# A change to a kernel

A Trainium2 kernel in raw Bass. Each change is traced through the code before it is run; then its result is given, and at the end why.

## The inputs

From the reference program:

~~~python
kernel_name = 'mk_hybrid_d1_jaxref_r4_faa3c6'
~~~

The reference program's inputs, by name, type and shape:

~~~text
L0_attn_a_x: float32 [4, 1024, 256]
L0_attn_a_Wq: float32 [256, 256]
L0_attn_a_Wk: float32 [256, 256]
L0_attn_a_Wv: float32 [256, 256]
L0_attn_a_Wbeta: float32 [256, 16]
L0_attn_a_Wg: float32 [256, 256]
L0_attn_a_Wout: float32 [256, 256]
L0_attn_a_ln_g: float32 [256]
L0_attn_a_ln_b: float32 [256]
L0_attn_b_w_q: float32 [256, 256]
L0_attn_b_b_q: float32 [256]
L0_attn_b_w_k: float32 [256, 256]
L0_attn_b_b_k: float32 [256]
L0_attn_b_w_v: float32 [256, 256]
L0_attn_b_b_v: float32 [256]
L0_attn_b_w_out: float32 [256, 256]
L0_attn_b_b_out: float32 [256]
L0_ffn_wf: float32 [256, 256]
L0_ffn_uf: float32 [256, 256]
L0_ffn_bf: float32 [256]
L0_ffn_wi: float32 [256, 256]
L0_ffn_ui: float32 [256, 256]
L0_ffn_bi: float32 [256]
L0_ffn_wc: float32 [256, 256]
L0_ffn_uc: float32 [256, 256]
L0_ffn_bc: float32 [256]
L0_ffn_wo: float32 [256, 256]
L0_ffn_uo: float32 [256, 256]
L0_ffn_bo: float32 [256]
L0_ffn_in_c: float32 [256]
~~~

## The kernel

This version passes the check below. Parts that the changes do not touch are left out, as marked.

~~~python
from contextlib import ExitStack
import concourse.bass as bass
from concourse import mybir
F32 = mybir.dt.float32
ALU = mybir.AluOpType
ACT = mybir.ActivationFunctionType
AX = mybir.AxisListType
B, S, HID, NH, D = 4, 1024, 256, 16, 16
P = 128
NC = S // P
KT = HID // P
TOK = B * P
HALF = 64
SUB = 32
NS = P // SUB
COL = SUB + 1
ND = D // 2 + 1
NI = D // 2
U = ND * NI
MIR = (ND - 2) * NI
PAIRS = U + MIR
# ... lines 22 to 24 left out
EPS = 1e-5
# ... lines 26 to 32 stand in the diff
        self.mv = sb(f"{name}_mv", [P, B, 2])
        self.rs = sb(f"{name}_rs", [P, B])
        self.last = sb(f"{name}_last", [P, 1])
# ... lines 36 to 39 left out
        self.rstd_done = sem(f"{name}_rstd_done")
        self.norm_done = sem(f"{name}_norm_done")
def wait(e, sem, count):
    if not isinstance(count, int) or count > 0:
        e.wait_ge(sem, count)
def block_kernel(nc, x, wqkvg, wbeta, wout, cols, rows, wx, wc, wattn, ident_d, out):
    rs_d = nc.dram_tensor("scan_in_dram", [NC, 2, 4, B, HID, HALF], F32, kind="Internal").ap()
# ... lines 47 to 49 left out
    vs_d = nc.dram_tensor("values_dram", [B, S, HID], F32, kind="Internal").ap()
# ... lines 51 to 54 left out
    vs_m = vs_d.rearrange("b (m p) d -> m p b d", p=P)
# ... lines 56 to 58 left out
    with ExitStack() as ctx:
        def sb(name, shape):
            return ctx.enter_context(nc.sbuf_tensor(name, shape, F32))
        def psum(name, shape):
            return ctx.enter_context(nc.psum_tensor(name, shape, F32))
        def sem(name):
            return ctx.enter_context(nc.semaphore(name))
        w_qkvg = sb("w_qkvg", [P, KT, 4 * HID])
        w_beta = sb("w_beta", [P, KT, NH])
        w_out = sb("w_out", [P, KT, HID])
        col = sb("col", [P, 18])
        hcol = sb("hcol", [P, 8])
        row = sb("row", [1, 2 * HID + P])
        w_x = sb("w_x", [P, KT, 4 * HID])
        w_c = sb("w_c", [P, KT, 4 * HID])
        w_g = sb("w_g", [P, KT, HID])
# ... lines 75 to 85 stand in the diff
        sq = sb("sq", [P, 2, 2 * HID])
# ... lines 87 to 95 left out
        st = sb("st", [P, 2, PAIRS, COL])
        ob = sb("ob", [P, 2, D, HALF])
        oH = sb("oH", [P, 2, KT, TOK])
        nrm = sb("nrm", [P, B, HID])
# ... lines 100 to 102 left out
        n2T = sb("n2T", [P, KT, TOK])
        n3T = sb("n3T", [P, KT, TOK])
# ... lines 105 to 110 stand in the diff
            "p (b j d) -> p b j d", b=B, j=NC)
        flat = dec[:, :, :, :].rearrange("p a b c -> p (a b c)")
        prob = flat[:, 0:S]
# ... lines 114 to 121 stand in the diff
        rq = sb("rq", [P, B])
        PB = psum("PB", [P, 2, 512])
        QB = psum("QB", [P, 2, 512])
        FB = psum("FB", [P, 2, 512])
# ... lines 126 to 129 left out
        ln_3 = LayerNorm(sb, sem, "ln_3")
        w_loaded = sem("w_loaded")
        const_set = sem("const_set")
        dve_const = sem("dve_const")
# ... lines 134 to 136 left out
        qk_mm = sem("qk_mm")
        sq_done = sem("sq_done")
        qk_copied = sem("qk_copied")
# ... lines 140 to 163 left out
        prod_done = sem("prod_done")
# ... lines 165 to 178 left out
        n2T_copied = sem("n2T_copied")
        cell_mm = sem("cell_mm")
        cell_act = sem("cell_act")
# ... lines 182 to 187 stand in the diff
        v_stored = sem("v_stored")
        n3t_done = sem("n3t_done")
        n3T_copied = sem("n3T_copied")
        wb_mm = sem("wb_mm")
        wb_done = sem("wb_done")
# ... lines 193 to 195 left out
        xa_loaded = sem("xa_loaded")
# ... lines 197 to 207 left out
        pt_act = sem("pt_act")
# ... lines 209 to 218 stand in the diff
                def call(step, *args):
# ... lines 220 to 237 left out
        def _(sp):
# ... lines 239 to 248 left out
            def after(*waits):
                waits = [(w, n if isinstance(n, int) else sp.snap(n)) for w, n in waits]
                if not all(isinstance(n, int) for _, n in waits):
                    sp.wait_ge(w_loaded, NW * DMA)
                for w, n in waits:
                    wait(sp, w, n)
# ... lines 255 to 261 left out
            def spill_item(m, j):
                after((staged, NITEM * m + j + 1))
                for hf in range(2):
                    dst = rs_d[m, hf, j // 2].rearrange("b f t -> f b t")[(j % 2) * P:(j % 2 + 1) * P]
                    src = stage[:, j % SLOTS, :].rearrange("p (b s t) -> p s b t", b=B, s=2)[:, hf]
                    sp.dma_start(dst, src).then_inc(spilled[j % SLOTS], DMA)
            def load_lay(m, hf):
                after(*((sp_, 4 * DMA * (m + 1)) for sp_ in spilled))
                src = rs_d[m, hf].rearrange("w b (h i) t -> (b h) w (i t)", h=NH)
                dst = lay[:, hf].rearrange("p w i t -> p w (i t)")
                n = D * HALF
                sp.dma_start(dst[0:64], src).then_inc(lay_loaded[hf], DMA)
                sp.dma_start(dst[64:128, :, 0:n // 2], src[:, :, n // 2:n]).then_inc(lay_loaded[hf], DMA)
                sp.dma_start(dst[64:128, :, n // 2:n], src[:, :, 0:n // 2]).then_inc(lay_loaded[hf], DMA)
            def spill_sums(m, hf):
                after((sum_copied, NS * m + 2 * hf + 2))
                t = slice(hf * HALF, (hf + 1) * HALF)
                sp.dma_start(os_m[m, 0][:, :, t], ob[0:64, hf]).then_inc(ob_spilled[hf], DMA)
                sp.dma_start(os_m[m, 1][:, 8:16, t], ob[64:128, hf, 0:8]).then_inc(ob_spilled[hf], DMA)
                sp.dma_start(os_m[m, 1][:, 0:8, t], ob[64:128, hf, 8:16]).then_inc(ob_spilled[hf], DMA)
# ... lines 282 to 288 stand in the diff
                                     os_f[m, a][ft * P:(ft + 1) * P]).then_inc(o_loaded, DMA)
            def load_gate(m):
                after((gate_spilled, 2 * DMA * (m + 1)))
                sp.dma_start(gl[:, :, :].rearrange("p k t -> p (k t)"), gs_d[m]).then_inc(gl_loaded, DMA)
            def load_xa(m):
                after((x2_stored, DMA * m))
                sp.dma_start(xr[:, :, :], x_m[m]).then_inc(xr_loaded, DMA)
            def store_xa(m):
                store_x(m, x2_m[m])
            def store_x(M, dst):
# ... lines 299 to 306 stand in the diff
                    sp.dma_start(ks_m[m, ft], n3T[:, ft, :].rearrange("p (b t) -> p b t", b=B)).then_inc(n3T_free, DMA)
            def one(i, pre, main, post, keys_):
# ... lines 309 to 319 stand in the diff
                main(spill_sums, 0)
# ... lines 321 to 361 left out
        def _(gp):
            def consts():
                gp.memset(eps4[:, :], EPS).then_inc(const_set, 1)
                gp.memset(mhalf[:, :], -0.5).then_inc(const_set, 1)
                gp.memset(dec[:, :, :, 0:1], 0.0).then_inc(const_set, 1)
                gp.memset(st[:, 0, :, 0:1], 0.0).then_inc(const_set, 1)
                gp.memset(ob[:, :, D - 1, :], 0.0).then_inc(const_set, 1)
                gp.memset(n3T[:, :, 0:1], 0.0).then_inc(n3T_free, 2 * DMA)
                gp.wait_ge(const_set, 5)
            def rstd(L, M):
# ... lines 372 to 384 stand in the diff
            def gating(m):
                gp.wait_ge(gl_loaded, DMA * (m + 1))
                for ft in range(KT):
                    gp.wait_ge(og_done, 2 * m + ft + 1)
                    gp.tensor_tensor(ogT[:, ft], ogT[:, ft], gl[:, ft], ALU.mult).then_inc(gated, 1)
# ... lines 390 to 402 left out
            def chunk_b(c):
                rstd(ln_2, NC + c)
                gp.wait_ge(xa_copied, c + 1)
                add_mlp(NC + c)
# ... lines 407 to 421 stand in the diff
            with gp.Fori(1, NC) as c:
                chunk_b(c)
        @block.scalar
        def _(act):
            def copy(dst, src, scale=1.0, bias=0.0):
                return act.activation(dst, src, ACT.Identity, scale=scale, bias=bias)
# ... lines 428 to 468 left out
            def scale_o(m):
                for ft in range(KT):
                    act.wait_ge(onT_done, 2 * m + ft + 1)
                    wait(act, y_mm, 2 * m)
                    copy(ogT[:, ft, :], QB[:, ft, :], scale=hcol[:, ft:ft + 1],
                         bias=hcol[:, 2 + ft:3 + ft]).then_inc(og_done, 1)
            def copy_n2T(M):
                for ft in range(KT):
                    act.wait_ge(n2t_done, 2 * M + ft + 1)
                    wait(act, h_mm, 2 * M)
# ... lines 479 to 508 stand in the diff
                pre(copy_qk, 1)
                pre(copy_qk, 2)
                pre(copy_qk, 3)
                pre(beta_tanh)
# ... lines 513 to 518 stand in the diff
                pre(gate_tanh, 0)
# ... lines 520 to 531 left out
                post(cell, 0)
                post(cell, 1)
                main(sums, 2)
# ... lines 535 to 540 stand in the diff
                    attn_weights()
            def softmax(c, b):
                n = 4 * c + b
                act.wait_ge(bias_done, n + 1)
                wait(act, pt_mm, 2 * n)
                act.activation(prob, JB[:, :, :].rearrange("p a n -> p (a n)"), ACT.Exp, scale=SCALE,
                               bias=mx[:, b % 2, 2:3], accum_out=mx[:, b % 2, 3:4]).then_inc(exp_done, 1)
            def copy_prob(c, b):
                n = 4 * c + b
# ... lines 550 to 560 stand in the diff
                    wait(act, score_mm, 4 * c)
                    copy(qT[:, et, :], PB[:, et, :], bias=q_bias[:, et:et + 1]).then_inc(q_copied, 1)
            def copy_xa(M):
                act.wait_ge(x3_done, 4 * (M - NC + 1))
                act.wait_ge(x2_stored, DMA * M)
                copy(xr[:, :, :], xa[:, :, :]).then_inc(xa_copied, 1)
            def chunk_b(c, mlp_of, last=False):
# ... lines 568 to 592 stand in the diff
            chunk_b(0, no_mlp)
            with act.Fori(1, NC - 1) as c:
                chunk_b(c, mlp_before(c))
            chunk_b(NC - 1, mlp_before(NC - 1), last=True)
            copy_xa(2 * NC - 1)
# ... lines 598 to 603 stand in the diff
            def mm(dst, lhsT, rhs, start, stop):
                return pe.matmul(dst, lhsT, rhs, start=start, stop=stop, skip_group_check=True)
            def turn_tiles(bank, src, ft):
                for b in range(B):
                    i = pe.transpose(bank[:, b * P:(b + 1) * P], src[:, b, ft * P:(ft + 1) * P], ident[:, :])
                return i
            def turn_x(m):
                pe.wait_ge(ln_x.norm_done, 4 * (m + 1))
# ... lines 612 to 626 stand in the diff
                        i = mm(PB[:, 0, b * NH:(b + 1) * NH], xnT[:, k, b * P:(b + 1) * P], w_beta[:, k, :],
                               b == 0 and k == 0, k == KT - 1)
                i.then_inc(beta_mm, 1)
            def project_t(m, n, ft, done):
                if n == 2 and ft == 0:
                    pe.wait_ge(qk_copied, 4 * m + 4)
# ... lines 633 to 654 left out
            def attn_weights():
# ... lines 656 to 670 left out
                i.then_inc(wb_mm, 1)
                for k in range(KT):
                    i = mm(QB[0:1, 0, 16:17], col[:, BQ + k:BQ + k + 1], col[:, BK + k:BK + k + 1], False, k == KT - 1)
                i.then_inc(wb_mm, 1)
# ... lines 675 to 703 stand in the diff
                                             oH[:, 0, ft, b * P:(b + 1) * P], ident[:, :])
                    i.then_inc(oT_done, 1)
            def turn_on(m):
                pe.wait_ge(ln_o.norm_done, 4 * (m + 1))
                for ft in range(KT):
                    turn_tiles(QB[:, ft, :], nrm, ft).then_inc(onT_done, 1)
# ... lines 710 to 717 left out
            def turn_n2(M):
                pe.wait_ge(ln_2.norm_done, 4 * (M + 1))
                for ft in range(KT):
                    turn_tiles(QB[:, ft, :], nrm, ft).then_inc(n2t_done, 1)
# ... lines 722 to 770 stand in the diff
                pre(turn_qk, 3)
                pre(turn_qk, 4)
# ... lines 773 to 779 stand in the diff
                post(cell_c, 1)
                main(sum_j, 2, 2)
                post(cell_x, 2)
                main(sum_j, 2, 3)
# ... lines 784 to 791 stand in the diff
                n = 4 * c + b
                wait(pe, exp_done, n)
                if isinstance(c, int) and c == 0:
# ... lines 795 to 802 left out
            def turn_prob(c, b):
                n = 4 * c + b
                pe.wait_ge(exp_done, n + 1)
                for j in range(2):
                    wait(pe, (pt_act, pt_dve)[j], n)
                    if b == 0:
                        pe.wait_ge(q_copied, 2 * (c + 1))
                        pe.wait_ge(rq_done, c + 1)
                    for t in range(4):
                        i = pe.transpose(PB[:, j, t * P:(t + 1) * P], prob[:, (4 * j + t) * P:(4 * j + t + 1) * P],
                                         ident[:, :])
                    i.then_inc(pt_mm, 1)
            def attend(c, b):
# ... lines 816 to 844 stand in the diff
                wait(pe, pt_dve, 4 * c)
                for et in range(KT):
                    for k in range(KT):
                        i = mm(PB[:, et, :], w_g[:, k, et * P:(et + 1) * P], xq[:, k, :], k == 0, k == KT - 1)
                    i.then_inc(q_mm, 1)
                pe.wait_ge(q_copied, 2 * c + 1)
                for b in range(B):
                    for k in range(KT):
# ... lines 853 to 895 stand in the diff
            pe.wait_ge(n3T_copied, 2 * NC)
            queries(0)
# ... lines 898 to 901 left out
            chunk_b(NC - 1, mlp_before(NC - 1), last=True)
            pe.wait_ge(x3_done, 4 * NC)
# ... lines 904 to 911 stand in the diff
                if isinstance(M, int) or not lag:
                    wait(dve, L.norm_done, 4 * M)
                else:
                    dve.wait_ge(prod_done, 2 * NS * (M + lag))
                for b in range(B):
                    ready(b)
                    dve.bn_stats(L.stats[:, b, :], src(b)).then_inc(L.stat_done, 1)
# ... lines 919 to 932 left out
            def consts():
                dve.wait_ge(w_loaded, NW * DMA)
                dve.tensor_scalar(hcol[:, 0:4], col[:, LNG:LNG + 4], 0.5, None, ALU.mult).then_inc(dve_const, 1)
                dve.tensor_scalar(hcol[:, 4:8], col[:, BF:BF + 4], 0.5, None, ALU.mult).then_inc(dve_const, 1)
                dve.tensor_scalar(w_c[:, :, :], w_c[:, :, :], 0.5, None, ALU.mult).then_inc(dve_const, 1)
# ... lines 938 to 946 stand in the diff
                norm_apply(ln_x, m, tile(xin), tile(xin))
            def square_sums(m, b):
                dve.wait_ge(sq_done, 4 * m + b + 1)
                wait(dve, ssmax_done, m)
                dve.tensor_reduce(ss[:, b * 32:(b + 1) * 32], sq[:, b % 2, :].rearrange("p (h i) -> p h i", i=D),
                                  AX.X, ALU.add).then_inc(ss_done, 1)
# ... lines 953 to 1007 left out
            def outputs(m, s, mirror):
                q, q_sh = views(Q_, s)
                if not mirror:
                    dve.wait_ge(carried, NS * m + s + 1)
                    v = pairs_out(st, s % 2, 0, ND)
                    dve.tensor_tensor(v, v, q_sh(0, ND), ALU.mult).then_inc(prod_done, 1)
                else:
                    v = pairs_out(st, s % 2, U, ND - 2)
                    dve.tensor_tensor(v, v, q(1, ND - 1), ALU.mult).then_inc(prod_done, 1)
            def o_tile(b):
                return QB[:, b // 2, (b % 2) * HID:(b % 2 + 1) * HID]
            def o_stats(m):
# ... lines 1020 to 1026 stand in the diff
                for j in range(2):
                    dve.wait_ge(y_mm, 2 * m + j + 1)
                    v = xr[:, 2 * j:2 * j + 2, :].rearrange("p b d -> p (b d)")
                    dve.tensor_tensor(v, v, QB[:, j, :], ALU.add).then_inc(x1_done, 1)
            def n2_stats(m):
                norm_stats(ln_2, m, tile(xr), lambda b: dve.wait_ge(x1_done, 2 * m + b // 2 + 1))
            def n2_norm(m):
# ... lines 1034 to 1052 stand in the diff
                dve.wait_ge(n2t_done, 2 * (m + 1))
                norm_apply(ln_3, m, tile(xr), tile(nrm))
            def one(i, pre, main, post, keys_):
# ... lines 1056 to 1101 left out
                post(cell, 2)
                main(scan, 3, True)
                main(carry, 3)
# ... lines 1105 to 1113 stand in the diff
                dve.wait_ge(score_mm, n + 1)
                wait(dve, recip_done, n - 1)
                dve.tensor_reduce(m_[:, 0:1], JB[:, :, :], AX.XY, ALU.max).then_inc(max_done, 1)
                dve.wait_ge(max_done, n + 1)
                dve.tensor_tensor(m_[:, 1:2], m_[:, 0:1], rq[:, b:b + 1], ALU.add).then_inc(bias_step, 1)
                dve.wait_ge(bias_step, 2 * n + 1)
                dve.tensor_tensor(m_[:, 1:2], rq[:, b:b + 1], m_[:, 1:2], ALU.subtract).then_inc(bias_step, 1)
                dve.wait_ge(bias_step, 2 * n + 2)
                dve.tensor_scalar(m_[:, 2:3], m_[:, 1:2], SCALE, None, ALU.mult).then_inc(bias_done, 1)
            def copy_prob(c, b):
                n = 4 * c + b
# ... lines 1125 to 1143 stand in the diff
                dve.tensor_copy(rq[:, :], PB[:, 0, 0:B]).then_inc(rq_done, 1)
                dve.wait_ge(rq_done, c + 1)
            def xa_stats(M):
                norm_stats(ln_2, M, tile(xa), lambda b: dve.wait_ge(x3_done, 4 * (M - NC) + b + 1))
            def xa_norm(M):
# ... lines 1149 to 1181 stand in the diff
            row_max(0, 0)
# ... lines 1183 to 1185 left out
            chunk_b(NC - 1, mlp_before(NC - 1), last=True)
            xa_stats(2 * NC - 1)
# ... lines 1188 to 1193 stand in the diff
def pair_views(lay, hf, w, t):
    return lambda d0, nd: _lay_view(lay, hf, w, t, [[0, nd if d0 == 0 else nd - d0], [HALF, NI], [1, SUB]], 0)
def shifted_views(lay, hf, w, t):
    return lambda d0, nd: _lay_view(lay, hf, w, t, [[HALF, nd if d0 == 0 else nd - d0], [HALF, NI], [1, SUB]], d0)
def pairs_out(buf, par, at, nd):
    return buf[:, par, at:at + nd * NI, 1:COL].rearrange("p (d i) t -> p d i t", i=NI)
# ... lines 1200 to 1227 left out
~~~

## The check

Each version is built for the chip and then run in the instruction-level simulator with its race detector on. The run must end, and the outputs must be finite and agree with the reference within bounds. A version can fail by a data race, a semaphore race, a deadlock, NaN or inf, wrong values, a read of memory that it has not written, or a refusal by the build. The simulator fills memory that was never written with NaN and refuses most reads of bytes that still belong to an earlier tile.

## Change 1, to the kernel above

~~~diff
--- before.py
+++ after.py
@@ -26,7 +26,7 @@
 SCALE = 1.0 / 16.0
 (LNG, LNB, BF, BI, BC, INC, BQ, BK, BV) = range(0, 18, 2)
 DMA = 16
-PARTS = 4
+PARTS = (0, 3, 6, 8, 12)
 class LayerNorm:
     def __init__(self, sb, sem, name):
         self.stats = sb(f"{name}_stats", [P, B, 6])
@@ -75,11 +75,12 @@
         w_vo = sb("w_vo", [P, KT, HID])
         q_bias = sb("q_bias", [P, 2 * KT])
         qk_const = sb("qk_const", [1, 1])
-        y_bias = sb("y_bias", [1, HID])
+        y_row = sb("y_row", [1, HID])
+        y_bias = sb("y_bias", [P, HID])
         ident = sb("ident", [P, P])
         eps4 = sb("eps4", [P, B])
-        mhalf = sb("mhalf", [P, P])
-        c0 = sb("c0", [P, KT, P])
+        mhalf = sb("mhalf", [P, B])
+        bias0 = sb("bias0", [P, 3 * KT])
         xin = sb("xin", [P, B, HID])
         xnT = sb("xnT", [P, KT, TOK])
         qk = sb("qk", [P, B, 2 * HID])
@@ -105,6 +106,7 @@
         gt = sb("gt", [P, 3, KT * P])
         c_init = sb("c_init", [P, KT])
         cc = sb("cc", [P, KT, P])
+        hu = sb("hu", [P, HID])
         hh = sb("hh", [P, 2, 2 * HID])
         keys = lay[:, :, :, :, :].rearrange("p a b c d -> p (a b c d)").rearrange("p (k b s) -> p k b s", k=KT, b=B)
         vals = st[:, :, :, :].rearrange("p a b c -> p (a b c)")[:, 0:B * NC * HID].rearrange(
@@ -114,8 +116,6 @@
         probT = flat[:, S:2 * S].rearrange("p (j q) -> p j q", j=NC)
         qT = flat[:, 2 * S:3 * S].rearrange("p (k t) -> p k t", k=KT)
         xq = flat[:, 3 * S:4 * S].rearrange("p (k t) -> p k t", k=KT)
-        ao = flat[:, 4 * S:4 * S + HID]
-        aoT = flat[:, 4 * S + HID:4 * S + 2 * HID].rearrange("p (k t) -> p k t", k=KT)
         w_raw = oH[:, :, :, :].rearrange("p a b c -> p (a b c)").rearrange("p (w k n) -> p w k n", w=4, k=KT)
         xa = xin
         mx = sb("mx", [P, 2, 8])
@@ -182,6 +182,15 @@
         cell_h = sem("cell_h")
         c_done = sem("c_done")
         h_mm = sem("h_mm")
+        u_mm = sem("u_mm")
+        u_copied = sem("u_copied")
+        h_sum = sem("h_sum")
+        folded = sem("folded")
+        vals_mm = sem("vals_mm")
+        vals_copied = sem("vals_copied")
+        vals_biased = sem("vals_biased")
+        first_bias = sem("first_bias")
+        y_row_done = sem("y_row_done")
         h_act = sem("h_act")
         x2_done = sem("x2_done")
         x2_stored = sem("x2_stored")
@@ -209,10 +218,6 @@
         pt_dve = sem("pt_dve")
         pv_mm = sem("pv_mm")
         recip_done = sem("recip_done")
-        ao_done = sem("ao_done")
-        aot_mm = sem("aot_mm")
-        aot_copied = sem("aot_copied")
-        ya_mm = sem("ya_mm")
         x3_done = sem("x3_done")
         def stages(i, steady=False):
             def stage(lag):
@@ -282,7 +287,7 @@
             def load_o(m):
                 after(*((ob_spilled[hf], 3 * DMA * (m + 1)) for hf in range(2)))
                 if isinstance(m, int) and m == 0:
-                    sp.wait_ge(wb_mm, 5)
+                    sp.wait_ge(wb_mm, 6)
                 for a in (1, 0):
                     for ft in range(KT):
                         sp.dma_start(oH[:, a, ft, :].rearrange("p (b t) -> p b t", b=B),
@@ -299,8 +304,8 @@
                 after((x2_done, 2 * (M + 1)))
                 sp.dma_start(dst, xr[:, :, :]).then_inc(x2_stored, DMA)
             def store_v(m):
-                after((ln_3.norm_done, 4 * (m + 1)))
-                sp.dma_start(vs_m[m], nrm[:, :, :]).then_inc(v_stored, DMA)
+                after((vals_biased, m + 1))
+                sp.dma_start(vs_m[m], hh[:, :, :].rearrange("p j (b d) -> p (j b) d", b=2)).then_inc(v_stored, DMA)
             def store_k(m):
                 for ft in range(KT):
                     after((n3T_copied, 2 * m + ft + 1))
@@ -309,11 +314,11 @@
                 pre(load_x)
                 post(spill_sums, 1)
                 main(load_lay, 1)
-                keys_(store_v)
                 keys_(store_k)
                 post(load_gate)
                 post(load_o)
                 post(load_xa)
+                keys_(store_v)
                 pre(spill_item, 0)
                 pre(spill_item, 1)
                 pre(spill_gate)
@@ -372,13 +377,24 @@
                 gp.wait_ge(L.mv_done, 4 * (M + 1))
                 gp.tensor_tensor(L.rs[:, :], L.mv[:, :, 1], eps4[:, :], ALU.add).then_inc(L.var_done, 1)
                 gp.wait_ge(L.var_done, M + 1)
-                gp.tensor_tensor(L.rs[:, :], L.rs[:, :], mhalf[:, 0:B], ALU.pow).then_inc(L.rstd_done, 1)
+                gp.tensor_tensor(L.rs[:, :], L.rs[:, :], mhalf[:, :], ALU.pow).then_inc(L.rstd_done, 1)
             def kk(m, s):
                 hf, par, t = s // 2, s % 2, (s % 2) * SUB
                 gp.wait_ge(lay_loaded[hf], 3 * DMA * (m + 1))
                 wait(gp, scan_done, 2 * NS * m + 2 * s - 2)
                 a, b_ = pair_views(lay, hf, K_, t), shifted_views(lay, hf, KB_, t)
                 gp.tensor_tensor(pairs_out(dec, par, 0, ND), a(0, ND), b_(0, ND), ALU.mult).then_inc(kk_done, 1)
+            def fold(m, s):
+                gp.wait_ge(prod_done, 2 * NS * m + 2 * s + 1)
+                near, far = pairs_out(st, s % 2, NI, 4), pairs_out(st, s % 2, 5 * NI, 4)
+                gp.tensor_tensor(near, near, far, ALU.add).then_inc(folded, 1)
+            def bias_vals(m):
+                gp.wait_ge(vals_copied, 2 * (m + 1))
+                if isinstance(m, int) and m == 0:
+                    gp.wait_ge(wb_done, 5)
+                v = hh[:, :, :].rearrange("p j (b d) -> p (j b) d", b=2)
+                gp.tensor_tensor(v, v, y_bias[:, :].unsqueeze(1).broadcast_to([P, B, HID]),
+                                 ALU.add).then_inc(vals_biased, 1)
             def add_halves(m):
                 gp.wait_ge(o_loaded, 4 * DMA * (m + 1))
                 gp.tensor_tensor(oH[:, 0], oH[:, 0], oH[:, 1], ALU.add).then_inc(osum_done, 1)
@@ -407,15 +423,20 @@
             def one(i, pre, main, post, keys_):
                 pre(norm_x)
                 keys_(norm_3)
+                main(fold, 0)
                 main(kk, 1)
+                keys_(bias_vals)
                 post(add_halves)
                 post(norm_o)
+                main(fold, 1)
                 main(kk, 2)
                 post(gating)
                 post(norm_2)
+                main(fold, 2)
                 main(kk, 3)
                 pre(kk, 0)
                 post(add_mlp)
+                main(fold, 3)
             consts()
             rounds(gp, one)
             chunk_b(0)
@@ -479,30 +500,46 @@
                     copy(n2T[:, ft, :], QB[:, ft, :]).then_inc(n2T_copied, 1)
             def cell(M, b):
                 wait(act, c_done, 4 * M + b)
+                if b == 0 and isinstance(M, int) and M == 0:
+                    act.wait_ge(first_bias, 2)
                 for g in range(3):
                     if g != 1:
                         act.wait_ge(cell_mm, 8 * M + 2 * b + (g // 2) + 1)
                     for mt in range(KT):
                         n = g * KT + mt
-                        bias = hcol[:, 4 + n:5 + n] if g < 2 else col[:, BC + mt:BC + mt + 1]
+                        if b == 0:
+                            bias = bias0[:, n:n + 1]
+                        else:
+                            bias = hcol[:, 4 + n:5 + n] if g < 2 else col[:, BC + mt:BC + mt + 1]
                         act.activation(gt[:, g, mt * P:(mt + 1) * P], FB[:, n // 4, (n % 4) * P:(n % 4 + 1) * P],
                                        ACT.Tanh, scale=0.5 if g < 2 else 1.0, bias=bias).then_inc(cell_act, 1)
+            def copy_u(M):
+                act.wait_ge(u_mm, M + 1)
+                wait(act, h_sum, 2 * M)
+                copy(hu[:, :], FB[:, 1, HID:2 * HID]).then_inc(u_copied, 1)
             def h_tanh(M):
                 for j in range(2):
-                    act.wait_ge(h_mm, 2 * M + j + 1)
-                    wait(act, x2_done, 2 * M)
-                    act.activation(hh[:, j, :], QB[:, j, :], ACT.Tanh).then_inc(h_act, 1)
+                    act.wait_ge(h_sum, 2 * M + j + 1)
+                    act.activation(hh[:, j, :], hh[:, j, :], ACT.Tanh).then_inc(h_act, 1)
             def keys_out(m):
                 for ft in range(KT):
                     act.wait_ge(n3t_done, 2 * m + ft + 1)
                     act.wait_ge(n3T_free, 2 * DMA * (m + 1))
                     copy(n3T[:, ft, :], QB[:, ft, :]).then_inc(n3T_copied, 1)
+            def copy_vals(m):
+                for j in range(2):
+                    act.wait_ge(vals_mm, 2 * m + j + 1)
+                    copy(hh[:, j, :], QB[:, j, :]).then_inc(vals_copied, 1)
             def attn_weights():
-                act.wait_ge(wb_mm, 5)
+                act.wait_ge(wb_mm, 6)
+                act.wait_ge(first_bias, 1)
                 copy(w_g[:, :, :], JB[:, 0, :].rearrange("p (k n) -> p k n", k=KT)).then_inc(wb_done, 1)
                 copy(w_vo[:, :, :], JB[:, 1, :].rearrange("p (k n) -> p k n", k=KT)).then_inc(wb_done, 1)
                 copy(q_bias[:, :], QB[:, 0, 0:2 * KT]).then_inc(wb_done, 1)
                 copy(qk_const[:, :], QB[0:1, 0, 16:17]).then_inc(wb_done, 1)
+                act.wait_ge(wb_mm, 7)
+                copy(y_bias[:, :], QB[:, 1, HID:2 * HID]).then_inc(wb_done, 1)
+                act.wait_ge(wb_done, 5)
             def one(i, pre, main, post, keys_):
                 pre(copy_xT)
                 pre(copy_qk, 0)
@@ -513,6 +550,7 @@
                 main(decay, 1)
                 keys_(keys_out)
                 pre(head_norms)
+                keys_(copy_vals)
                 pre(copy_v, 0)
                 pre(copy_v, 1)
                 main(sums, 0)
@@ -535,6 +573,7 @@
                 post(cell, 2)
                 post(cell, 3)
                 pre(decay, 0)
+                post(copy_u)
                 post(h_tanh)
                 main(sums, 3)
                 if isinstance(i, int) and i == -1:
@@ -550,11 +589,6 @@
                 act.wait_ge(pt_mm, 2 * n + 1)
                 wait(act, pv_mm, n)
                 copy(probT[:, 0:4, :], PB[:, 0, :].rearrange("p (j q) -> p j q", j=4)).then_inc(pt_act, 1)
-            def copy_ao(c, b):
-                n = 4 * c + b
-                act.wait_ge(aot_mm, n + 1)
-                wait(act, ya_mm, n)
-                copy(aoT[:, :, :], QB[:, 1, 0:HID].rearrange("p (k t) -> p k t", k=KT)).then_inc(aot_copied, 1)
             def copy_q(c):
                 for et in range(KT):
                     act.wait_ge(q_mm, 2 * c + et + 1)
@@ -568,25 +602,23 @@
                 mlp_of(copy_xa)
                 copy_prob(c, 0)
                 softmax(c, 1)
-                mlp_of(copy_n2T)
-                copy_ao(c, 0)
-                mlp_of(cell, 0)
                 copy_prob(c, 1)
                 softmax(c, 2)
+                mlp_of(copy_n2T)
+                copy_prob(c, 2)
+                mlp_of(cell, 0)
+                softmax(c, 3)
                 mlp_of(cell, 1)
-                copy_ao(c, 1)
-                copy_prob(c, 2)
-                softmax(c, 3)
+                copy_prob(c, 3)
                 mlp_of(cell, 2)
-                copy_ao(c, 2)
-                mlp_of(cell, 3)
-                copy_prob(c, 3)
                 if not last:
                     copy_q(c + 1)
+                mlp_of(cell, 3)
+                if not last:
                     softmax(c + 1, 0)
+                mlp_of(copy_u)
                 mlp_of(h_tanh)
-                copy_ao(c, 3)
-            act.wait_ge(dve_const, 6)
+            act.wait_ge(dve_const, 4)
             rounds(act, one)
             copy_q(0)
             softmax(0, 0)
@@ -598,6 +630,7 @@
             copy_n2T(2 * NC - 1)
             for b in range(B):
                 cell(2 * NC - 1, b)
+            copy_u(2 * NC - 1)
             h_tanh(2 * NC - 1)
         @block.tensor
         def _(pe):
@@ -612,15 +645,15 @@
                 for ft in range(KT):
                     wait(pe, staged, NITEM * m - ft)
                     turn_tiles(PB[:, ft, :], xin, ft).then_inc(xT_done, 1)
-            def project_qk(m):
+            def project_qk(m, b):
                 pe.wait_ge(xT_copied, 2 * (m + 1))
-                for b in range(B):
-                    if b >= 2:
-                        pe.wait_ge(qk_copied, 4 * m + b - 1)
-                    for k in range(KT):
-                        i = mm(PB[:, b % 2, :], xnT[:, k, b * P:(b + 1) * P], w_qkvg[:, k, 0:2 * HID],
-                               k == 0, k == KT - 1)
-                    i.then_inc(qk_mm, 1)
+                if b >= 2:
+                    pe.wait_ge(qk_copied, 4 * m + b - 1)
+                for k in range(KT):
+                    i = mm(PB[:, b % 2, :], xnT[:, k, b * P:(b + 1) * P], w_qkvg[:, k, 0:2 * HID],
+                           k == 0, k == KT - 1)
+                i.then_inc(qk_mm, 1)
+            def project_beta(m):
                 pe.wait_ge(qk_copied, 4 * m + 3)
                 for b in range(B):
                     for k in range(KT):
@@ -675,29 +708,38 @@
                 for k in range(KT):
                     i = mm(QB[0:1, 1, 0:HID], col[:, BV + k:BV + k + 1], w_raw[:, 3, k, :], k == 0, k == KT - 1)
                 i.then_inc(wb_mm, 1)
-            def sum_j(m, s, part=None):
-                if not part:
+                for n in range(3 * KT):
+                    for k in range(KT):
+                        i = mm(QB[:, 0, 32 + n:33 + n], w_c[:, k, n * P:(n + 1) * P], c_init[:, k:k + 1],
+                               False, k == KT - 1)
+                i.then_inc(wb_mm, 1)
+                pe.wait_ge(y_row_done, 1)
+                mm(QB[:, 1, HID:2 * HID], row[:, 2 * HID:2 * HID + P], y_row[:, :], True, True).then_inc(wb_mm, 1)
+            def sum_j(m, s, part):
+                if part == 0:
                     pe.wait_ge(prod_done, 2 * NS * m + 2 * s + 2)
                     wait(pe, sum_copied, NS * m + s - 1)
                     if isinstance(m, int) and m == 0 and s < 2:
                         pe.wait_ge(wb_done, 5)
+                if part == 3:
+                    pe.wait_ge(folded, NS * m + s + 1)
                 par = s % 2
-                order = [(0, 0)] + [(1, d) for d in range(ND - 2, 0, -1)] + [(0, d) for d in range(1, ND)]
-                for n, (mirror, d) in enumerate(order):
-                    if part is not None and n * PARTS // len(order) != part:
-                        continue
+                order = [(0, 0)] + [(1, d) for d in range(ND - 2, 0, -1)] + [(0, d) for d in range(1, 5)]
+                for n in range(PARTS[part], PARTS[part + 1]):
+                    mirror, d = order[n]
                     at = U + (d - 1) * NI if mirror else d * NI
                     lo = d if mirror else 0
                     i = mm(JB[:, par, lo * SUB:(lo + NI) * SUB], ident[:, :], st[:, par, at:at + NI, 1:COL],
                            n == 0, n == len(order) - 1)
-                if part is None or part == PARTS - 1:
+                if part == 3:
                     i.then_inc(sum_done, 1)
             def turn_o(m):
                 pe.wait_ge(osum_done, m + 1)
                 if isinstance(m, int) and m == 0:
                     pe.wait_ge(wb_done, 5)
+                    pe.wait_ge(first_bias, 1)
                 for j in range(2):
-                    wait(pe, n3T_copied, 2 * m)
+                    wait(pe, vals_copied, 2 * m)
                     for b in (2 * j, 2 * j + 1):
                         for ft in range(KT):
                             i = pe.transpose(QB[:, j, (b % 2) * HID + ft * P:(b % 2) * HID + (ft + 1) * P],
@@ -722,49 +764,71 @@
             def cell_x(M, b):
                 pe.wait_ge(n2T_copied, 2 * (M + 1))
                 wait(pe, cell_act, 24 * M + 6 * b)
+                if b == 0:
+                    wait(pe, u_copied, M)
                 for n in range(3 * KT):
                     for k in range(KT):
-                        mm(FB[:, n // 4, (n % 4) * P:(n % 4 + 1) * P], w_x[:, k, n * P:(n + 1) * P],
-                           n2T[:, k, b * P:(b + 1) * P], n % 4 == 0 and k == 0, False)
+                        i = mm(FB[:, n // 4, (n % 4) * P:(n % 4 + 1) * P], w_x[:, k, n * P:(n + 1) * P],
+                               n2T[:, k, b * P:(b + 1) * P], n % 4 == 0 and k == 0, b == 0 and k == KT - 1)
+                    if b == 0 and n in (3, 5):
+                        i.then_inc(cell_mm, 1)
             def cell_c(M, b):
-                if b:
-                    pe.wait_ge(c_done, 4 * M + b)
-                cell = cc if b else c0
+                pe.wait_ge(c_done, 4 * M + b)
                 for n in range(3 * KT):
                     for k in range(KT):
                         i = mm(FB[:, n // 4, (n % 4) * P:(n % 4 + 1) * P], w_c[:, k, n * P:(n + 1) * P],
-                               cell[:, k, :], False, k == KT - 1)
+                               cc[:, k, :], False, k == KT - 1)
                     if n in (3, 5):
                         i.then_inc(cell_mm, 1)
-            def hidden(M):
+            def hidden_x(M, j):
+                pe.wait_ge(n2T_copied, 2 * (M + 1))
+                for b in (2 * j, 2 * j + 1):
+                    for k in range(KT):
+                        i = mm(QB[:, j, (b % 2) * HID:(b % 2 + 1) * HID], n2T[:, k, b * P:(b + 1) * P],
+                               w_x[:, k, 3 * HID:4 * HID], b % 2 == 0 and k == 0, k == KT - 1)
+                i.then_inc(h_mm, 1)
+            def hidden_c(M):
                 pe.wait_ge(c_done, 4 * (M + 1))
+                for k in range(KT):
+                    mm(FB[:, 1, HID:2 * HID], cc[:, k, :], w_c[:, k, 3 * HID:4 * HID], k == 0, False)
+                mm(FB[:, 1, HID:2 * HID], row[:, 2 * HID:2 * HID + P], row[:, 0:HID], False, True).then_inc(u_mm, 1)
+            def keys_out(m):
+                pe.wait_ge(ln_3.norm_done, 4 * (m + 1))
+                pe.wait_ge(h_sum, 2 * (m + 1))
+                for ft in range(KT):
+                    turn_tiles(QB[:, ft, :], nrm, ft).then_inc(n3t_done, 1)
+            def project_vals(m):
+                pe.wait_ge(n3T_copied, 2 * (m + 1))
                 for j in range(2):
                     for b in (2 * j, 2 * j + 1):
-                        dst = QB[:, j, (b % 2) * HID:(b % 2 + 1) * HID]
                         for k in range(KT):
-                            mm(dst, n2T[:, k, b * P:(b + 1) * P], w_x[:, k, 3 * HID:4 * HID], b % 2 == 0 and k == 0, False)
-                        for k in range(KT):
-                            mm(dst, cc[:, k, :], w_c[:, k, 3 * HID:4 * HID], False, False)
-                        i = mm(dst, row[:, 2 * HID:2 * HID + P], row[:, 0:HID], False, True)
-                    i.then_inc(h_mm, 1)
-            def keys_out(m):
-                pe.wait_ge(ln_3.norm_done, 4 * (m + 1))
-                pe.wait_ge(h_act, 2 * (m + 1))
-                for ft in range(KT):
-                    turn_tiles(QB[:, ft, :], nrm, ft).then_inc(n3t_done, 1)
+                            i = mm(QB[:, j, (b % 2) * HID:(b % 2 + 1) * HID], n3T[:, k, b * P:(b + 1) * P],
+                                   w_vo[:, k, :], b % 2 == 0 and k == 0, k == KT - 1)
+                    i.then_inc(vals_mm, 1)
             def one(i, pre, main, post, keys_):
                 pre(turn_x)
-                pre(project_qk)
+                pre(project_qk, 0)
+                pre(project_qk, 1)
+                pre(project_qk, 2)
+                pre(project_qk, 3)
+                pre(project_beta)
                 keys_(keys_out)
                 pre(project_v, 0)
                 pre(project_v, 1)
+                keys_(project_vals)
                 post(turn_o)
-                main(sum_j, 0)
+                main(sum_j, 0, 0)
+                main(sum_j, 0, 1)
+                main(sum_j, 0, 2)
+                main(sum_j, 0, 3)
                 pre(project_g, 0)
                 pre(project_g, 1)
                 post(turn_on)
                 post(project_o)
-                main(sum_j, 1)
+                main(sum_j, 1, 0)
+                main(sum_j, 1, 1)
+                main(sum_j, 1, 2)
+                main(sum_j, 1, 3)
                 pre(turn_qk, 0)
                 pre(turn_qk, 1)
                 pre(turn_qk, 2)
@@ -773,7 +837,6 @@
                 pre(turn_qk, 5)
                 post(turn_n2)
                 post(cell_x, 0)
-                post(cell_c, 0)
                 main(sum_j, 2, 0)
                 post(cell_x, 1)
                 main(sum_j, 2, 1)
@@ -784,8 +847,13 @@
                 post(cell_c, 2)
                 post(cell_x, 3)
                 post(cell_c, 3)
-                post(hidden)
-                main(sum_j, 3)
+                post(hidden_x, 0)
+                post(hidden_x, 1)
+                post(hidden_c)
+                main(sum_j, 3, 0)
+                main(sum_j, 3, 1)
+                main(sum_j, 3, 2)
+                main(sum_j, 3, 3)
                 if isinstance(i, int) and i == -1:
                     attn_weights()
             def score(c, b):
@@ -816,29 +884,14 @@
                 n = 4 * c + b
                 pe.wait_ge(pt_act, n + 1)
                 pe.wait_ge(pt_dve, n + 1)
-                wait(pe, x3_done, n)
                 if isinstance(c, int) and c == 0:
                     pe.wait_ge(vals_loaded[b], DMA)
+                wait(pe, x3_done, n - 1)
                 if not (isinstance(c, int) and c == 0):
-                    if b == 0:
-                        pe.wait_ge(n2T_copied, 2 * (NC + c))
-                    if b == B - 1:
-                        pe.wait_ge(h_act, 2 * (NC + c))
+                    pe.wait_ge(h_sum if b < 2 else n2T_copied, 2 * (NC + c) - 3 + b)
                 for t in range(NC):
-                    i = mm(QB[:, 0, 0:HID], probT[:, t, :], vals[:, b, t, :], t == 0, t == NC - 1)
+                    i = mm(QB[:, b % 2, 0:HID], probT[:, t, :], vals[:, b, t, :], t == 0, t == NC - 1)
                 i.then_inc(pv_mm, 1)
-            def turn_ao(c, b):
-                n = 4 * c + b
-                pe.wait_ge(ao_done, n + 1)
-                for k in range(KT):
-                    i = pe.transpose(QB[:, 1, k * P:(k + 1) * P], ao[:, k * P:(k + 1) * P], ident[:, :])
-                i.then_inc(aot_mm, 1)
-            def project_y(c, b):
-                n = 4 * c + b
-                pe.wait_ge(aot_copied, n + 1)
-                for k in range(KT):
-                    mm(QB[:, 0, HID:2 * HID], aoT[:, k, :], w_vo[:, k, :], k == 0, False)
-                mm(QB[:, 0, HID:2 * HID], row[:, 2 * HID:2 * HID + P], y_bias[:, :], False, True).then_inc(ya_mm, 1)
             def queries(c):
                 pe.wait_ge(xq_loaded, 2 * DMA * (c + 1))
                 wait(pe, pt_act, 4 * c)
@@ -853,43 +906,42 @@
                         mm(PB[:, 0, b:b + 1], xq[:, k, b * P:(b + 1) * P], q_bias[:, 2 + k:3 + k], b == 0 and k == 0, False)
                     i = mm(PB[:, 0, b:b + 1], row[:, 2 * HID:2 * HID + P], qk_const[:, :], False, True)
                 i.then_inc(rq_mm, 1)
+            def free_banks(M):
+                pe.wait_ge(x3_done, 4 * (M - NC) + 6)
+            def free_bank(M, j):
+                pe.wait_ge(x3_done, 4 * (M - NC) + 7 + j)
             def chunk_b(c, mlp_of, last=False):
                 turn_prob(c, 0)
                 score(c, 1)
-                wait(pe, x3_done, 4 * c)
-                mlp_of(turn_n2)
                 attend(c, 0)
-                mlp_of(cell_x, 0)
-                turn_ao(c, 0)
-                mlp_of(cell_c, 0)
-                project_y(c, 0)
                 turn_prob(c, 1)
                 score(c, 2)
-                mlp_of(cell_x, 1)
                 attend(c, 1)
-                mlp_of(cell_c, 1)
-                turn_ao(c, 1)
-                project_y(c, 1)
+                mlp_of(free_banks)
+                mlp_of(turn_n2)
                 turn_prob(c, 2)
                 score(c, 3)
+                mlp_of(cell_x, 0)
+                attend(c, 2)
+                mlp_of(cell_x, 1)
+                mlp_of(cell_c, 1)
+                turn_prob(c, 3)
                 mlp_of(cell_x, 2)
-                attend(c, 2)
+                attend(c, 3)
                 mlp_of(cell_c, 2)
-                turn_ao(c, 2)
-                project_y(c, 2)
-                turn_prob(c, 3)
                 mlp_of(cell_x, 3)
+                if not last:
+                    queries(c + 1)
                 mlp_of(cell_c, 3)
                 if not last:
-                    queries(c + 1)
                     score(c + 1, 0)
-                pe.wait_ge(x3_done, 4 * c + 3)
-                mlp_of(hidden)
-                attend(c, 3)
-                turn_ao(c, 3)
-                project_y(c, 3)
+                mlp_of(free_bank, 0)
+                mlp_of(hidden_x, 0)
+                mlp_of(free_bank, 1)
+                mlp_of(hidden_x, 1)
+                mlp_of(hidden_c)
             pe.wait_ge(w_loaded, NW * DMA)
-            pe.wait_ge(dve_const, 6)
+            pe.wait_ge(dve_const, 4)
             rounds(pe, one)
             pe.wait_ge(staged, NITEM * NC)
             pe.wait_ge(sum_copied, NS * NC)
@@ -904,8 +956,11 @@
             turn_n2(2 * NC - 1)
             for b in range(B):
                 cell_x(2 * NC - 1, b)
-                cell_c(2 * NC - 1, b)
-            hidden(2 * NC - 1)
+                if b:
+                    cell_c(2 * NC - 1, b)
+            for j in range(2):
+                hidden_x(2 * NC - 1, j)
+            hidden_c(2 * NC - 1)
         @block.vector
         def _(dve):
             def norm_stats(L, M, src, ready, lag=0):
@@ -938,9 +993,6 @@
                 dve.tensor_scalar(c_init[:, :], col[:, INC:INC + 2], 2.0, None, ALU.mult).then_inc(dve_const, 1)
                 dve.wait_ge(dve_const, 4)
                 dve.wait_ge(const_set, 5)
-                for k in range(KT):
-                    dve.tensor_scalar(c0[:, k, :], mhalf[:, :], 0.0, c_init[:, k:k + 1], ALU.mult, ALU.add).then_inc(dve_const, 1)
-                dve.wait_ge(dve_const, 6)
             def x_stats(m):
                 norm_stats(ln_x, m, tile(xin), lambda b: dve.wait_ge(x_loaded, DMA * (m + 1)))
             def x_norm(m):
@@ -1020,7 +1072,6 @@
                 norm_stats(ln_o, m, o_tile, lambda b: dve.wait_ge(oT_done, 2 * m + b // 2 + 1))
             def o_norm(m):
                 wait(dve, n3t_done, 2 * m)
-                wait(dve, v_stored, DMA * m)
                 norm_apply(ln_o, m, o_tile, tile(nrm))
             def add_y(m):
                 dve.wait_ge(xr_loaded, DMA * (m + 1))
@@ -1034,19 +1085,34 @@
                 dve.wait_ge(onT_done, 2 * (m + 1))
                 norm_apply(ln_2, m, tile(xr), tile(nrm))
             def cell(M, b):
-                before = cc if b else c0
                 dve.wait_ge(cell_act, 24 * M + 6 * b + 6)
                 wait(dve, c_done, 4 * M + b)
-                c_in = before[:, :, :].rearrange("p k t -> p (k t)")
-                dve.scalar_tensor_tensor(out=gt[:, 0, :], in0=gt[:, 0, :], scalar=1.0, in1=c_in,
+                if b == 0:
+                    before = c_init[:, :].unsqueeze(2).broadcast_to([P, KT, P])
+                else:
+                    before = cc[:, :, :]
+                forget = gt[:, 0, :].rearrange("p (k t) -> p k t", k=KT)
+                dve.scalar_tensor_tensor(out=forget, in0=forget, scalar=1.0, in1=before,
                                          op0=ALU.add, op1=ALU.mult).then_inc(cell_h, 1)
                 dve.scalar_tensor_tensor(out=gt[:, 1, :], in0=gt[:, 1, :], scalar=1.0, in1=gt[:, 2, :],
                                          op0=ALU.add, op1=ALU.mult).then_inc(cell_h, 1)
                 dve.wait_ge(cell_h, 8 * M + 2 * b + 2)
                 if b == 0:
-                    wait(dve, h_mm, 2 * M)
+                    wait(dve, u_mm, M)
                 dve.scalar_tensor_tensor(out=cc[:, :, :].rearrange("p k t -> p (k t)"), in0=gt[:, 0, :], scalar=0.5,
                                          in1=gt[:, 1, :], op0=ALU.mult, op1=ALU.add).then_inc(c_done, 1)
+            def hidden_sum(M):
+                dve.wait_ge(u_copied, M + 1)
+                wait(dve, x2_done, 2 * M)
+                for j in range(2):
+                    dve.wait_ge(h_mm, 2 * M + j + 1)
+                    dve.tensor_tensor(hh[:, j, :].rearrange("p (b d) -> p b d", b=2),
+                                      QB[:, j, :].rearrange("p (b d) -> p b d", b=2),
+                                      hu[:, :].unsqueeze(1).broadcast_to([P, 2, HID]),
+                                      ALU.add).then_inc(h_sum, 1)
+            def hidden_sum_a(m):
+                wait(dve, v_stored, DMA * m)
+                hidden_sum(m)
             def n3_stats(m):
                 norm_stats(ln_3, m, tile(xr), lambda b: dve.wait_ge(x2_done, 2 * m + b // 2 + 1), lag=2)
             def n3_norm(m):
@@ -1105,9 +1171,15 @@
                 main(outputs, 3, False)
                 post(cell, 3)
                 main(outputs, 3, True)
+                post(hidden_sum_a)
                 if isinstance(i, int) and i == -1:
                     dve.wait_ge(wb_mm, 5)
-                    dve.tensor_tensor(y_bias[:, :], row[:, HID:2 * HID], QB[0:1, 1, 0:HID], ALU.add).then_inc(wb_done, 1)
+                    dve.tensor_tensor(y_row[:, :], row[:, HID:2 * HID], QB[0:1, 1, 0:HID], ALU.add).then_inc(y_row_done, 1)
+                    dve.wait_ge(wb_mm, 6)
+                    dve.tensor_tensor(bias0[:, :], col[:, BF:BF + 3 * KT], QB[:, 0, 32:32 + 3 * KT],
+                                      ALU.add).then_inc(first_bias, 1)
+                    dve.wait_ge(first_bias, 1)
+                    dve.tensor_scalar(bias0[:, 0:2 * KT], bias0[:, 0:2 * KT], 0.5, None, ALU.mult).then_inc(first_bias, 1)
             def row_max(c, b):
                 n = 4 * c + b
                 m_ = mx[:, b % 2, :]
@@ -1125,19 +1197,15 @@
                 dve.wait_ge(pt_mm, 2 * n + 2)
                 wait(dve, pv_mm, n)
                 dve.tensor_copy(probT[:, 4:8, :], PB[:, 1, :].rearrange("p (j q) -> p j q", j=4)).then_inc(pt_dve, 1)
-            def scale_ao(c, b):
+            def add_attended(c, b):
                 n = 4 * c + b
                 dve.wait_ge(exp_done, n + 1)
                 dve.reciprocal(mx[:, b % 2, 4:5], mx[:, b % 2, 3:4]).then_inc(recip_done, 1)
                 dve.wait_ge(recip_done, n + 1)
+                dve.wait_ge(xa_loaded, DMA * (c + 1))
                 dve.wait_ge(pv_mm, n + 1)
-                wait(dve, aot_mm, n)
-                dve.tensor_scalar(ao, QB[:, 0, 0:HID], mx[:, b % 2, 4:5], None, ALU.mult).then_inc(ao_done, 1)
-            def add_ya(c, b):
-                n = 4 * c + b
-                dve.wait_ge(xa_loaded, DMA * (c + 1))
-                dve.wait_ge(ya_mm, n + 1)
-                dve.tensor_tensor(xa[:, b, :], xa[:, b, :], QB[:, 0, HID:2 * HID], ALU.add).then_inc(x3_done, 1)
+                dve.scalar_tensor_tensor(out=xa[:, b, :], in0=QB[:, b % 2, 0:HID], scalar=mx[:, b % 2, 4:5],
+                                         in1=xa[:, b, :], op0=ALU.mult, op1=ALU.add).then_inc(x3_done, 1)
             def copy_rq(c):
                 dve.wait_ge(rq_mm, c + 1)
                 wait(dve, bias_done, 4 * c)
@@ -1149,33 +1217,29 @@
                 dve.wait_ge(n2t_done, 2 * M)
                 if isinstance(M, int) and M == NC:
                     dve.wait_ge(n3t_done, 2 * NC)
-                    dve.wait_ge(v_stored, DMA * NC)
                 norm_apply(ln_2, M, tile(xa), tile(nrm))
             def chunk_b(c, mlp_of, last=False):
                 mlp_of(xa_stats)
                 copy_prob(c, 0)
+                row_max(c, 1)
                 mlp_of(xa_norm)
-                row_max(c, 1)
-                scale_ao(c, 0)
-                add_ya(c, 0)
-                mlp_of(cell, 0)
+                add_attended(c, 0)
                 copy_prob(c, 1)
                 row_max(c, 2)
-                scale_ao(c, 1)
-                mlp_of(cell, 1)
-                add_ya(c, 1)
+                add_attended(c, 1)
+                mlp_of(cell, 0)
                 copy_prob(c, 2)
                 row_max(c, 3)
-                scale_ao(c, 2)
-                add_ya(c, 2)
+                add_attended(c, 2)
+                mlp_of(cell, 1)
+                copy_prob(c, 3)
                 mlp_of(cell, 2)
-                copy_prob(c, 3)
+                add_attended(c, 3)
                 mlp_of(cell, 3)
                 if not last:
                     copy_rq(c + 1)
                     row_max(c + 1, 0)
-                scale_ao(c, 3)
-                add_ya(c, 3)
+                mlp_of(hidden_sum)
             consts()
             rounds(dve, one)
             copy_rq(0)
@@ -1188,6 +1252,7 @@
             xa_norm(2 * NC - 1)
             for b in range(B):
                 cell(2 * NC - 1, b)
+            hidden_sum(2 * NC - 1)
 def _lay_view(lay, hf, w, t, pattern, first):
     base = lay[:, hf, w, first:first + 1, t:t + SUB]
     return bass.AP(base.tensor, base.offset, [list(base.ap[0])] + pattern)
~~~

### Trace

1. Inventory, in diff order.
- `PARTS` becomes cut points.
- Buffers: `y_row` and `hu` are new, `y_bias` is now [P, HID], `mhalf` shrinks to [P, B], `c0` gives way to `bias0`, and `ao`/`aoT` go.
- Semaphores: nine are added and four removed.
- SP: `load_o` waits `wb_mm` 6. `store_v` reads `hh` and moves later.
- Pool: `fold` on `st` and `bias_vals` on `hh` are new.
- ACT: `cell` uses `bias0`. `copy_u`, `copy_vals` and a 128-row `y_bias` copy are new. `h_tanh` runs in place.
- PE: bias columns go to QB bank 0 and y to QB bank 1. `sum_j` has 12 terms. `cell_c(…,0)` goes, `hidden` splits, `project_vals` is new, `attend` alternates banks, and `turn_ao`/`project_y` go.
- DVE: `hidden_sum`, `add_attended` and the bias0 work are new, and waits on `v_stored` are dropped.

2. Does the shortened sum keep every term? `order` has 1 + 7 + 4 = 12 entries and the cuts are 0, 3, 6, 8, 12. Indices 8..11 are the direct d = 1..4. `fold` adds slots 5*NI.. (d = 5..8) onto NI.. (d = 1..4). All direct terms use `lo = 0`, so they share one JB destination and the sum is preserved. Part 3 alone reads folded slots, after `folded >= NS*m+s+1`.

3. Does `fold` race with DVE? It waits `prod_done` 2*NS*m+2s+1, the direct product; the mirror product writes from U = 72, beyond slot 71. Column 0 is excluded by `1:COL`. `sum_done` comes from part 3, after `folded`, so anything that waited for PE's reads of `st` also covers the fold. Shapes are [P,4,8,32] on both sides.

4. Can `fold` before `kk` deadlock? `kk(m,s+1)` now needs the direct output of s. The printed DVE tail has `carry,3`, `outputs,3,False`, `cell,3`, `outputs,3,True`. The earlier DVE order is left out, including where `o_stats` sits against outputs(0). For s = 2, the PE order already demanded outputs(2) before `cell_x` 1. For s = 0 and 1 this remains open. In the last phase of a round, `fold 3` follows `add_mlp`, which needs `h_act`. That needs `hidden_sum_a`, then `copy_u`, then `hidden_c`, all ahead of `sum_j(3,3)`, so there is no cycle there.

5. The one-time weights at i = -1. PE reaches `wb_mm` 5, then writes QB bank 0 columns 32..37 while DVE reads QB bank 1 row 0: different banks. PE then waits `y_row_done` before writing bank 1. DVE reads bank 0 after 6. ACT waits `wb_mm` 6 and `first_bias` 1 before reading bank 0, so the two readers do not collide. ACT reads bank 1 after 7. `wb_done` is five ACT copies, total 5. The start=False columns rely on bits cleared by the q_bias group, whose lines are partly left out; column 16 rests on the same clearing.

6. Is `bias0` right? `c_init` is doubled and `w_c` is halved, so the product is the true term. Columns BF..BF+5 are 4..9, matching n = 0..5. The first four are halved for scale 0.5. ACT waits `first_bias` 2 at M = 0. `dve_const` has exactly four increments left, and both waits are 4.

7. Cell counts: for b = 0 `cell_x` increments at n = 3 and 5, for b = 1..3 `cell_c` does, giving 8 per M as `8*M+2*b` expects. `before` at b = 0 is c_init broadcast over P, and `cc` is first written there. `cc` overwritten at b = 0 waits `u_mm` M, the last reader.

8. Does u in FB bank 1 columns 256..511 collide? `hidden_c` waits `c_done` 4(M+1), which follows `cell_act` for b = 3, so ACT has left the bank. Its start flag clears bits, not data, and the gate sums are already used. The next `cell_x(…,0)` waits `u_copied` M. `copy_u` waits `h_sum` 2M before overwriting `hu`. Values agree: the old code added the same final `cc` term for every b.

9. `hh` has several tenants. `copy_vals(m)` follows `vals_mm`, `n3T_copied`, `ln_3.norm_done` and `x2_done`, so `add_mlp(m)` has read it. `bias_vals` follows both copies, and `store_v` follows `vals_biased`. `hidden_sum_a` of chunk m waits `v_stored` DMA*m, which covers chunks 0..m-1 and is issued in the same round. In the second half, PE needs `vals_loaded`, which can only follow the stores, before the x3 chain that precedes `hidden_sum(NC)`.

10. QB in rounds: `keys_out` waits `h_sum` 2(m+1). `project_vals` waits both `n3T_copied`. `turn_o` waits `vals_copied` 2m, and at m = 0 `wb_done` 5 and `first_bias`. `n3T` is rewritten after the next `n3t_done`, which PE completes after the previous `project_vals`; the Trainium skill's TensorE page has matmuls complete in program order. `nrm` loses its DMA reader, so dropping `v_stored` from `o_norm` and `xa_norm` is sound.

11. Attention banks, chunk c, M = NC+c-1. b = 0 waits `h_sum` 2(NC+c)-3 = 2(M-1)+1, so old bank 0 was read. b = 1 waits one more. b = 2 waits `n2T_copied` 2M+1 and b = 3 waits 2M+2. `x3_done` n-1 covers item n-2, the same bank. `free_banks` is 4c+2 and `free_bank` is 4c+3 and 4c+4. All match.

12. Loop order, middle trip. After `attend 1`, DVE adds 0 and 1, freeing `turn_n2`. ACT `copy_n2T` follows PE `turn_n2`, and `copy_prob 2`, `cell 0` follow PE `turn_prob 2`, `cell_x 0`. DVE `cell 0` then gives `copy_prob 2`, which opens `attend 2`. `softmax 3` follows `row_max 3`. `cell 1` precedes `copy_prob 3` on both engines, then `attend 3`. `copy_q` precedes ACT `cell 3`, and `queries` precedes `cell_c 3`. `row_max(c+1,0)` precedes `hidden_sum`, and softmax precedes `copy_u`. No cycle.

13. `mx`: `row_max(c,2)` waits `recip_done` 4c+1 and stands after `add_attended(c,0)`; parity 1 is alike. xa is normalised before the first add. `add_attended` has one PSUM input, one SBUF input and a [P,1] scalar, which is legal. Softmax weights sum to one after the reciprocal, so adding y_bias into the values is exact algebra.

14. Tail: `turn_n2(2NC-1)` waits a norm issued on DVE after `hidden_sum(2NC-2)`, so QB is free. Space: +1024 (`y_row`) +1024 (`hu`) +24 -496 -1024 is 552 bytes; the full total cannot be formed.

15. Weighing: no printed line shows a fault. The riskiest new access is `hidden_sum_a` writing `hh`, closed by `wait(dve, v_stored, DMA * m)`. The leftover risk is a cycle through the unprinted DVE order with `fold` ahead of `kk` and `add_halves`, or an unprinted use of narrowed `mhalf`. The forecast is a pass.

Verdict before the run: it passes the check (chance of passing: 82 in 100).

### Result

The version passed the check.

## Why change 1 passed

A near version failed with a data race:

~~~text
RaceCondition: Single-core race (core 0)
READ(st) without proper synchronization with prior op WRITE(st) which is Pool instruction #17, but this READ is only synchronized with Pool instructions through #16.
Prior Instruction I-673 :  PL TensorTensor wait:S[prod_done]>=1 out=[dt.float32@st_set+265:[[8448, 128], [33, 32], [1, 32]]] in=[dt.float32@st_set+265:[[8448, 128], [33, 32], [1, 32]], dt.float32@st_set+1321:[[8448, 128], [33, 32], [1, 32]]] op=AluOpType.add  update:S[folded]++1
[cut]
~~~

From that version to this one:

~~~diff
--- before.py
+++ after.py
@@ -27,5 +27,5 @@
 (LNG, LNB, BF, BI, BC, INC, BQ, BK, BV) = range(0, 18, 2)
 DMA = 16
-PARTS = 4
+PARTS = (0, 3, 6, 8, 12)
 class LayerNorm:
     def __init__(self, sb, sem, name):
@@ -614,6 +614,7 @@
                 if not last:
                     copy_q(c + 1)
+                mlp_of(cell, 3)
+                if not last:
                     softmax(c + 1, 0)
-                mlp_of(cell, 3)
                 mlp_of(copy_u)
                 mlp_of(h_tanh)
@@ -721,9 +722,9 @@
                     if isinstance(m, int) and m == 0 and s < 2:
                         pe.wait_ge(wb_done, 5)
-                if part == PARTS - 1:
+                if part == 3:
                     pe.wait_ge(folded, NS * m + s + 1)
                 par = s % 2
                 order = [(0, 0)] + [(1, d) for d in range(ND - 2, 0, -1)] + [(0, d) for d in range(1, 5)]
-                for n in range(3 * part, min(3 * part + 3, len(order))):
+                for n in range(PARTS[part], PARTS[part + 1]):
                     mirror, d = order[n]
                     at = U + (d - 1) * NI if mirror else d * NI
@@ -731,5 +732,5 @@
                     i = mm(JB[:, par, lo * SUB:(lo + NI) * SUB], ident[:, :], st[:, par, at:at + NI, 1:COL],
                            n == 0, n == len(order) - 1)
-                if part == PARTS - 1:
+                if part == 3:
                     i.then_inc(sum_done, 1)
             def turn_o(m):
~~~

The easiest place to break was the in-place fold on `st` beside the sums PE reads in parts. `fold` adds direct slots d = 5..8 onto d = 1..4. PE is held for that by `pe.wait_ge(folded, NS * m + s + 1)`, at the head of part 3. `order` has 12 entries: `(0, 0)` at index 0, seven mirrors at 1..7, and direct d = 1..4 at 8..11. The cut `PARTS[3]` = 8 therefore puts every folded slot after the wait. Slot 0 and the mirror slots, from U = 72 up, are not touched by `fold`.

The near version cut evenly with `range(3 * part, min(3 * part + 3, len(order)))`. Part 2 then held 6, 7 and 8, and index 8 (d = 1) was read before the wait. The message fits: the Pool add waiting `prod_done` >= 1 writes from `st_set+265`, and 8 * 33 + 1 = 265 is slot NI past column 0. The READ is synchronised only through Pool #16, not #17. The message does not print the reader; the part 2 matmul is the likely one.

The deciding rule, that a read on one engine needs a wait covering another engine's write, comes from the message. The Trainium skill's architecture overview likewise says engines synchronize only through semaphores.

The trace in hindsight. The forecast was right. Step 2 decided it: it recounted the 12 entries, put direct d = 1..4 at indices 8..11, and noted that only part 3 reads folded slots, after `folded`. Steps 4 and 5 rested partly on left-out lines: the earlier DVE order, and the q_bias group that should clear the bits for the start=False columns. The pass settles in the build and the simulator the doubts over a cycle, over those columns, over narrowed `mhalf` and over space. The chip was not run.

To carry over. When a sum is issued in parts and one part carries the wait for an in-place update, list the term indices of each part and check that no updated slot falls in a part issued before that wait.
